# A change to a kernel

A Trainium2 kernel in raw Bass. Each change is traced through the code before it is run; then its result is given, and at the end why.

## The inputs

The reference program's inputs, by name, type and shape:

~~~text
x: float32 [8, 128, 512]
ctx_4096: float32 [8, 128, 512]
mask_BxSxS2_bk0: bool [8, 128, 128]
mask_BxSxS2_ff0: float32 [8, 128, 128]
L0_xattn_position_bias: float32 [32, 128, 128]
L0_xattn_ln_weight: float32 [512]
L0_xattn_w_q: float32 [4096, 512]
L0_xattn_w_k: float32 [4096, 512]
L0_xattn_w_v: float32 [4096, 512]
L0_xattn_w_out: float32 [512, 4096]
L0_ffn_W_org: float32 [512, 512]
L0_ffn_lora_down: float32 [8, 512, 64]
L0_ffn_lora_up: float32 [8, 64, 512]
L0_ffn_lora_keys: float32 [8, 128]
L0_ffn_Wq: float32 [128, 512]
L1_xattn_Wq: float32 [512, 512]
L1_xattn_Wk: float32 [512, 128]
L1_xattn_Wv: float32 [512, 128]
L1_xattn_Wo: float32 [512, 512]
L1_ffn_Wq: float32 [64, 512]
L1_ffn_Wr: float32 [48, 64]
L1_ffn_aux_keys: float32 [128, 64]
L1_ffn_aux_values: float32 [128, 512]
L1_ffn_Wvd: float32 [32, 512]
L1_ffn_Wvu: float32 [512, 32]
L1_ffn_Wu1: float32 [128, 512]
L1_ffn_bu1: float32 [128]
L1_ffn_Wu2: float32 [1, 128]
L1_ffn_bu2: float32 [1]
L1_ffn_gate_w1: float32 []
L1_ffn_gate_bias: float32 []
L1_ffn_log_rel: float32 [128]
L2_xattn_conv_w: float32 [1, 2, 7]
L2_xattn_bn_gamma: float32 [1]
L2_xattn_bn_beta: float32 [1]
L2_ffn_W_base: float32 [512, 512]
L2_ffn_b_base: float32 [512]
L2_ffn_W_router: float32 [8, 512]
L2_ffn_lora_A: float32 [8, 16, 512]
L2_ffn_lora_B: float32 [8, 512, 16]
L3_xattn_wq: float32 [512, 4096]
L3_xattn_wk: float32 [512, 1024]
L3_xattn_wv: float32 [512, 1024]
L3_xattn_wo: float32 [4096, 512]
L3_ffn_route_w: float32 [8, 512]
L3_ffn_A: float32 [8, 16, 512]
L3_ffn_Bw: float32 [8, 512, 16]
~~~

## The kernel

This version passes the check below. Parts that the changes do not touch are left out, as marked.

~~~python
import numpy as np
import concourse.bass as bass
from concourse import mybir
from contextlib import ExitStack
F32 = mybir.dt.float32
F32R = mybir.dt.float32r
U8 = mybir.dt.uint8
BF16 = mybir.dt.bfloat16
ALU = mybir.AluOpType
ACT = mybir.ActivationFunctionType
AX = mybir.AxisListType
P = 128
B = 8
D = 512
DC = D // P
# ... lines 16 to 21 left out
def wait(eng, sem, value):
    if not (isinstance(value, int) and value <= 0):
        eng.wait_ge(sem, value)
# ... lines 25 to 32 left out
class Core:
    def __init__(self, nc, ctx):
        self.nc, self.ctx = nc, ctx
        self.held = []
        self.x = self.sb(ctx, "x", [P, B, D])
        self.ident = self.sb(ctx, "ident", [P, P])
        self.neg_half = self.sb(ctx, "neg_half", [P, B])
        self.stats = self.sb(ctx, "stats", [P, B, 6])
# ... lines 41 to 46 left out
        self.psum = ctx.enter_context(nc.psum_tensor("bank", [P, 8, 512], F32))
        self.bank = [self.psum[:, n, :] for n in range(8)]
        self.const_ready = self.sem("const_ready")
        self.stats_done = self.sem("stats_done")
        self.mv_done = self.sem("mv_done")
# ... lines 52 to 69 left out
    def sb(self, ctx, name, shape, dt=F32):
        return ctx.enter_context(self.nc.sbuf_tensor(name, shape, dt))
    def pair(self, ctx, name, shape):
        return (self.sb(ctx, name + "_hi", shape, F32R), self.sb(ctx, name + "_lo", shape, F32R))
    def sem(self, name):
        handle = self.nc.alloc_semaphore(name=name)
        self.held.append(handle)
        return handle
# ... lines 78 to 82 left out
def norm_stage(core, xn, xt, loads, act_first=None, pool_then=None, act_then=None, dve_then=None, banks=B,
               pe_first=None, pe_then=None):
# ... lines 85 to 162 left out
class Handover:
    def __init__(self, core, sem, xn, xt, bank_of, split=True):
        self.core, self.xn, self.xt, self.bank_of = core, xn, xt, bank_of
        self.copied = sem("copied")
# ... lines 167 to 170 left out
        core = self.core
# ... lines 172 to 176 left out
    def spread(self, dve, b):
        core = self.core
        core.statistics(dve, b)
        dve.wait_ge(core.stats_done, B * self.n + b + 1)
        dve.bn_aggr(core.mv[:, b, :], core.stats[:, b, :]).then_inc(core.mv_done, 1)
    def root(self, pool, b):
        core = self.core
# ... lines 184 to 192 left out
        core = self.core
# ... lines 194 to 199 left out
        core = self.core
# ... lines 201 to 206 left out
        core = self.core
        act.wait_ge(core.xt_full, B * self.n + b + 1)
        act.activation(self.xt[0][:, :, b * P:(b + 1) * P], self.columns(b), ACT.Copy).then_inc(core.xt_hi, 1)
    def copy(self, act, b):
        act.wait_ge(self.core.xt_full, B * self.n + b + 1)
        act.activation(self.xt[:, :, b * P:(b + 1) * P], self.columns(b), ACT.Copy).then_inc(self.copied, 1)
    def low(self, dve, b):
        core = self.core
# ... lines 215 to 226 left out
class L0Ffn:
    RING = (0, 1, 4, 5)
    def __init__(self, core, dram, ctx):
        E, R, EC = 8, 64, 4
        self.core, self.dram, self.E, self.R, self.EC = core, dram, E, R, EC
        sb = lambda name, shape, dt=F32: core.sb(ctx, "l0f_" + name, shape, dt)
        sem = lambda name: core.sem("l0f_" + name)
# ... lines 234 to 244 left out
        self.raw = [sb(f"raw{n}", [P, 2, D]) for n in range(self.RAWS)]
        xn = sb("xn", [P, BH, D])
        self.w_org, self.w_up = pair("w_org", [P, DC, D]), pair("w_up", [P, EC, D])
        self.h = pair("h", [P, EC, T])
        self.norm = Handover(core, sem, xn, self.xt, lambda b: core.bank[(6, 7, 2, 3, 4, 5, 6, 7)[b]])
        self.norm.claim()
        self.keys_loaded, self.w_hi, self.by_pool = sem("keys_loaded"), sem("w_hi"), sem("by_pool")
# ... lines 252 to 259 left out
        for name, w in (("L0f_down", self.w_down), ("L0f_org", self.w_org), ("L0f_up", self.w_up)):
            self.pieces += [(name, w, 0, 2, D), (name, w, 2, 2, D)]
# ... lines 262 to 276 left out
    def low(self, pool, n):
        pool.wait_ge(self.w_hi, n + 1)
        pool.tensor_tensor(self.target(n, 1), self.raw_view(n), as_f32(self.target(n, 0)), ALU.subtract
                           ).then_inc(self.core.l1_kv_split if n == 7 else self.by_pool, 1)
    def sync(self, sp):
        sp.dma_start(self.keys[:, :], self.dram["L0f_keys"]).then_inc(self.keys_loaded, 16)
        for n in range(3, 8):
            sp.wait_ge(self.by_pool, n - 2)
            self.load(sp, n)
    def gpsimd(self, pool):
        for n in range(3, 8):
            self.low(pool, n)
# ... lines 289 to 300 left out
    def tensor(self, pe, turn_x, added, first_added):
        core, bank, xt, h, ring = self.core, self.core.bank, self.xt, self.h, self.RING
# ... lines 303 to 316 left out
        pe.wait_ge(self.by_pool, 1)
# ... lines 318 to 320 left out
        pe.wait_ge(self.by_pool, 3)
# ... lines 322 to 340 left out
        pe.wait_ge(self.by_pool, 7)
# ... lines 342 to 354 left out
        core, x, bank, h, ring = self.core, self.core.x, self.core.bank, self.h, self.RING
# ... lines 356 to 395 left out
def l0_layer(core, dram):
    nc, x, bank = core.nc, core.x, core.bank
    core.norms += 1
    core.powers += 1
    with ExitStack() as ctx:
        sb = lambda name, shape, dt=F32: core.sb(ctx, "l0x_" + name, shape, dt)
        pair = lambda name, shape: core.pair(ctx, "l0x_" + name, shape)
        sem = lambda name: core.sem("l0x_" + name)
# ... lines 404 to 407 left out
        with ExitStack() as early:
            lnw, mask_u8 = core.sb(early, "l0x_lnw", [P, D]), core.sb(early, "l0x_mask_u8", [P, B, P], U8)
# ... lines 410 to 418 left out
        with ExitStack() as early:
            xr = core.sb(early, "l0x_xr", [P, B, D])
        with ExitStack() as early:
            x_sum = core.sb(early, "l0x_x_sum", [P, 4, 2, HALF])
        raw_o, w_o = sb("raw_o", [P, 2, D]), pair("w_o", [P, 2, D])
# ... lines 424 to 484 left out
        with nc.Block() as block:
# ... lines 486 to 909 left out
            def _(dve):
# ... lines 911 to 952 left out
                def add_out(item, b, bk):
                    dve.wait_ge(ring_full, item + b + 1)
                    dve.tensor_tensor(x[:, b, :], x[:, b, :], bank[bk][:, :], ALU.add).then_inc(ring_drained, 1)
# ... lines 956 to 1075 left out
                def period(p, first, last):
# ... lines 1077 to 1082 left out
                    else:
# ... lines 1084 to 1089 left out
                        for m in range(4):
                            add_out(at(p, "out"), 2 * m, OUT_BANKS[2 * m % 4])
                            add_out(at(p, "out"), 2 * m + 1, OUT_BANKS[(2 * m + 1) % 4])
# ... lines 1093 to 1096 left out
                    if last:
                        last_step()
                        return
                    step_odd(p, first)
                def last_step():
                    add_bias(LAST, 1, lambda: copy_probs(LAST - 1))
                    heads_low(LAST - 1, 0)
                    normalise(LAST, 1)
                    rank_round(N - 2, ROUNDS)
                    rank_end(N - 2)
                    copy_probs(LAST)
                    heads_low(LAST, 1)
                def add_last(b):
                    dve.wait_ge(ring_full, OUT_LAST + b + 1)
                    dve.tensor_tensor(x[:, b, :], x[:, b, :], bank[last_bank(b)][:, :], ALU.add).then_inc(ring_drained, 1)
                    dve.wait_ge(ring_drained, ADDED + b)
                    ffn.norm.spread(dve, b)
                pairs(period, dve)
                for b in range(BH):
                    add_last(b)
                norm = ffn.norm
                norm.low(dve, 0)
                norm.low(dve, 1)
                add_last(4)
                norm.low(dve, 2)
                norm.low(dve, 3)
                add_last(5)
                add_last(6)
                add_last(7)
                for b in range(BH, B):
                    norm.low(dve, b)
                def rank_on(b):
                    if b == 0:
                        rank_start(N - 1)
                        rank_round(N - 1, 0)
                    if b < ROUNDS:
                        rank_round(N - 1, b + 1)
                    elif b == ROUNDS:
                        rank_end(N - 1)
                ffn.vector(dve, rank_on)
L1_GROUPS, L1_QUERIES, L1_DIM = 8, 4, 16
def l1_layer(core, dram, ahead, ffn):
    nc, x, bank, psum = core.nc, core.x, core.bank, core.psum
    KV, G, HD = L1_GROUPS, L1_QUERIES, L1_DIM
    COLS, COL_TILES = 32, 4
    QUADS, ROWS, PARTS, KEY_PARTS = 4, 32, (0, 1, 0), (0, 0, 1)
# ... lines 1143 to 1148 stand in the diff
    core.norms += 1
    core.powers += 1
    with ExitStack() as ctx:
        sb = lambda name, shape, dt=F32: core.sb(ctx, "l1x_" + name, shape, dt)
        pair = lambda name, shape: core.pair(ctx, "l1x_" + name, shape)
        sem = lambda name: core.sem("l1x_" + name)
        raw_loaded, w_hi, w_ready = sem("raw_loaded"), sem("w_hi"), sem("w_ready")
        q = core.cin
        kd = sb("kd", [P, QUADS, 2, T], F32R)
        w_o = pair("w_o", [P, G, D])
        v = sb("v", [P, B, KV, COLS])
        with ExitStack() as early:
            xt = [core.pair(early, f"l1x_xt{half}", [P, DC, HALF]) for half in range(2)]
            kt = core.pair(early, "l1x_kt", [P, T])
            vt = core.sb(early, "l1x_vt", [P, T])
        probs_t = [sb(f"probs_t{n}", [P, KV, G, P]) for n in range(2)]
        probs = [sb(f"probs{n}", [P, KV, P]) for n in range(2)]
        ot, inv = sb("ot", [P, 2, G, P]), sb("inv", [P, G * KV])
# ... lines 1167 to 1172 stand in the diff
        first_hi, first_lo = sem("first_hi"), sem("first_lo")
        kt_full, kt_hi, kt_done, kd_done = sem("kt_full"), sem("kt_hi"), sem("kt_done"), sem("kd_done")
        vt_full, vt_done, v_full, v_done = sem("vt_full"), sem("vt_done"), sem("v_full"), sem("v_done")
        xt_hi, q_full, q_hi, q_done = sem("xt_hi"), sem("q_full"), sem("q_hi"), sem("q_done")
        s_full, top_done, shifted, exp_done = sem("s_full"), sem("top_done"), sem("shifted"), sem("exp_done")
        t_full, t_done = sem("t_full"), sem("t_done")
        pv_full, ot_done, n_full, inv_done, a_done = (sem("pv_full"), sem("ot_done"), sem("n_full"), sem("inv_done"),
                                                      sem("a_done"))
        at_full, at_hi, at_done, o_full, o_done = sem("at_full"), sem("at_hi"), sem("at_done"), sem("o_full"), sem("o_done")
        xt_bank = lambda b: (b + BH) % B
        q_bank = lambda half, g: bank[BH + g if half == 0 else 6 + g % 2]
        in_half = lambda b: slice(b % BH * P, (b % BH + 1) * P)
        half_of = lambda half: slice(half * HALF, (half + 1) * HALF)
        def score_banks(u):
            return psum[:, 2 * (u % 2):2 * (u % 2) + 2, :].rearrange("p r (m k) -> p (r m) k", m=BH)
        with nc.Block() as block:
            @block.sync
            def _(sp):
                sp.dma_start(raw[:, :, :], dram["L1x_wq"]).then_inc(raw_loaded, 16)
                sp.wait_ge(kd_zero, 2)
                sp.wait_ge(kt_done, 2)
                for s, part in enumerate(KEY_PARTS):
                    for j in range(QUADS):
                        for m in range(2):
                            head = slice(j * ROWS + m * HD, j * ROWS + (m + 1) * HD)
                            sp.dma_start(as_f32(kd[s * ROWS + m * HD:s * ROWS + (m + 1) * HD, j, m, :]),
                                         as_f32(kt[part][head, :])
                                         ).then_inc(kd_done, 16)
                sp.wait_ge(w_ready, 1)
                sp.wait_ge(raw_loaded, 16)
                sp.dma_start(raw[:, :, :], dram["L1x_wo"]).then_inc(raw_loaded, 16)
                def stack_queries(b):
                    for s, part in enumerate(PARTS):
                        for j in range(QUADS):
                            sp.dma_start(as_f32(stack[b % 2][s * ROWS:(s + 1) * ROWS, :, j, :]),
                                         as_f32(q[part][j * ROWS:(j + 1) * ROWS, :, b * P:(b + 1) * P])
                                         ).then_inc(stacked[b % 2], 16)
                sp.wait_ge(q_done, G)
                sp.wait_ge(vt_full, 2)
                stack_queries(1)
                for b in range(2, B):
                    if b == BH:
                        sp.wait_ge(q_done, 2 * G)
                        sp.wait_ge(w_ready, 2)
                        ffn.load(sp)
                    sp.wait_ge(s_full, G * (b - 1))
                    stack_queries(b)
                sp.wait_ge(s_full, UNITS)
                sp.dma_start(ahead.rope[:, :, :], dram["L3_rope"]).then_inc(ahead.rope_loaded, 16)
                sp.wait_ge(pv_full, 2 * B - 2)
                for i in range(8):
                    ahead.load(sp, i)
            @block.gpsimd
            def _(pool):
                pool.wait_ge(core.var_done, n_power + 1)
                pool.tensor_tensor(core.rstd[:, :], core.var_eps[:, :], core.neg_half[:, :], ALU.pow
                                   ).then_inc(core.rstd_done, 1)
                pool.wait_ge(core.xn_done, B * (n_norm + 1))
                pool.memset(as_f32(kd[:, QUADS - 1, :, :]), 0.0).then_inc(kd_zero, 1)
                def split_low(n, w):
                    pool.wait_ge(w_hi, n + 1)
                    pool.tensor_tensor(w[1][:, :, :], raw[:, :, :], as_f32(w[0][:, :, :]), ALU.subtract
                                       ).then_inc(w_ready, 1)
                split_low(0, w_q)
# ... lines 1237 to 1243 stand in the diff
                    for half in range(2):
                        for c in range(DC):
                            mm = product(pe, bank[2 * n + half][:, :], [w_kv[s][:, c, n * P:(n + 1) * P] for s in range(2)],
                                         [core.cin[s][:, c, half_of(half)] for s in range(2)], c == 0, c == DC - 1)
                        mm.then_inc(done, 1)
                def transpose_x(b):
                    pe.wait_ge(core.xn_done, B * n_norm + b + 1)
                    for c in range(DC):
                        mm = pe.transpose(bank[xt_bank(b)][:, c * P:(c + 1) * P], xn[:, b, c * P:(c + 1) * P],
                                          core.ident[:, :])
                    mm.then_inc(core.xt_full, 1)
                pe.wait_ge(core.l1_kv_split, 1)
                from_context(0, kt_full)
                for b in range(BH):
                    transpose_x(b)
                from_context(1, vt_full)
                pe.wait_ge(kt_done, 2)
                transpose_x(BH)
                transpose_x(BH + 1)
                pe.wait_ge(vt_done, 2)
                transpose_x(BH + 2)
                transpose_x(BH + 3)
                def query(half, g):
                    for c in range(DC):
                        mm = product(pe, q_bank(half, g)[:, :], [w_q[s][:, c, g * P:(g + 1) * P] for s in range(2)],
                                     [xt[half][s][:, c, :] for s in range(2)], c == 0, c == DC - 1)
                    mm.then_inc(q_full, 1)
                def scores(u):
                    b, g = u // G, u % G
                    tokens = slice(b * P, (b + 1) * P)
                    wait(pe, shifted, u - 1)
                    if b == 0:
                        pe.wait_ge(first_hi, 2 * QUADS * (g + 1))
                        pe.wait_ge(first_lo, QUADS * (g + 1))
                    elif g == 0:
                        pe.wait_ge(stacked[b % 2], LANDED * ((b + 1) // 2))
                    for j in range(QUADS):
                        mm = pe.matmul(bank[2 * (u % 2) + j // 2][:, j % 2 * 2 * P:(j % 2 + 1) * 2 * P]
                                       .rearrange("p (m k) -> p m k", m=2), stack[b % 2][0:STACK, g, j, :],
                                       kd[0:STACK, j, :, tokens], start=True, stop=True)
                    mm.then_inc(s_full, 1)
                def transpose_probs(u):
                    pe.wait_ge(exp_done, u + 1)
                    wait(pe, t_done, u)
                    for m in range(KV):
                        mm = pe.transpose(bank[4 + m // BH][:, (m % BH) * P:(m % BH + 1) * P], probs[u % 2][:, m, :],
                                          core.ident[:, :])
# ... lines 1291 to 1297 stand in the diff
                                       v[:, b, n, :], probs_t[b % 2][:, n, :, :], start=True, stop=True)
                    mm.then_inc(pv_full, 1)
                def turn_back(b):
                    pe.wait_ge(ot_done, b + 1)
                    for g in range(G):
                        for h in range(2):
                            mm = pe.transpose(bank[6 + g // 2][:, (g % 2) * 2 * P + h * P:(g % 2) * 2 * P + (h + 1) * P],
                                              ot[:, h, g, :], core.ident[:, :])
                    mm.then_inc(n_full, 1)
                def transpose_result(b):
                    pe.wait_ge(a_done, b + 1)
                    for g in range(G):
                        mm = pe.transpose(bank[6][:, g * P:(g + 1) * P], a[:, g, :, :].rearrange("p n d -> p (n d)"),
                                          core.ident[:, :])
                    mm.then_inc(at_full, 1)
                def project_out(b, part):
                    pe.wait_ge(at_done, b + 1)
                    for g in range(2 * part, 2 * part + 2):
                        mm = product(pe, bank[7][:, :], [at[s][:, g, :] for s in range(2)],
                                     [w_o[s][:, g, :] for s in range(2)], g == 0, g == G - 1)
                    if part == 1:
                        mm.then_inc(o_full, 1)
                pe.wait_ge(w_ready, 1)
                pe.wait_ge(core.xt_copied, B * n_norm + BH)
                for g in range(G):
                    query(0, g)
                pe.wait_ge(core.xt_copied, B * n_norm + B)
                pe.wait_ge(kd_done, 2 * LANDED)
                pe.wait_ge(q_done, 2)
                scores(0)
                scores(1)
                for half in range(2):
                    for y in range(BH):
                        b = half * BH + y
                        mm = pe.transpose(bank[4 + half][:, y * P:(y + 1) * P], vt[:, b * P:(b + 1) * P], core.ident[:, :])
                    mm.then_inc(v_full, 1)
                pe.wait_ge(q_done, G - 1)
                query(1, 0)
                for u in range(2, UNITS):
                    b, phase = (u - 6) // G, (u - 6) % G
                    live = b >= 0
                    if u == 2:
                        pe.wait_ge(q_done, G)
                        pe.wait_ge(v_done, 2)
                    if u == 6:
                        pe.wait_ge(q_done, 2 * G)
                        pe.wait_ge(w_ready, 2)
                    scores(u)
                    if live and phase == 0:
                        weigh_values(b, 0)
                        weigh_values(b, 1)
                    if live and phase == 1:
                        turn_back(b)
                    if live and phase == 2:
                        transpose_result(b)
                    if live and phase == 3:
# ... lines 1354 to 1358 left out
                    if live and phase == 3:
# ... lines 1360 to 1384 left out
                ffn.tensor(pe, o_done, B)
            @block.scalar
            def _(act):
                act.activation(kd[:, 0:QUADS - 1, :, :].rearrange("p j m t -> p (j m t)"),
                               core.ident[:, 0:1].to_broadcast([P, (QUADS - 1) * 2 * T]), ACT.Copy, scale=0.0
                               ).then_inc(kd_zero, 1)
                act.wait_ge(raw_loaded, 16)
                act.activation(w_q[0][:, :, :], raw[:, :, :], ACT.Copy).then_inc(w_hi, 1)
                for half in range(2):
                    act.wait_ge(kt_full, half + 1)
                    act.activation(kt[0][:, half_of(half)], bank[half][:, :], ACT.Copy).then_inc(kt_hi, 1)
                def x_high(b):
                    act.wait_ge(core.xt_full, B * n_norm + b + 1)
                    act.activation(xt[b // BH][0][:, :, in_half(b)],
                                   bank[xt_bank(b)][:, :].rearrange("p (c t) -> p c t", c=DC), ACT.Copy).then_inc(xt_hi, 1)
                for b in range(BH):
                    x_high(b)
                for half in range(2):
                    act.wait_ge(vt_full, half + 1)
                    act.activation(vt[:, half_of(half)], bank[2 + half][:, :], ACT.Copy).then_inc(vt_done, 1)
                for b in range(BH, B):
                    x_high(b)
                def query_high(half, g):
                    act.wait_ge(q_full, half * G + g + 1)
                    act.activation(q[0][:, g, half_of(half)], q_bank(half, g)[:, :], ACT.Copy, scale=SCALE
                                   ).then_inc(q_hi, 1)
                def stack_high(g):
                    act.wait_ge(q_hi, g + 1)
                    for s in (0, 2):
                        for j in range(QUADS):
                            act.activation(stack[0][s * ROWS:(s + 1) * ROWS, g, j, :],
                                           as_f32(q[0][j * ROWS:(j + 1) * ROWS, g, 0:P]), ACT.Copy).then_inc(first_hi, 1)
                for g in range(G):
                    query_high(0, g)
                    stack_high(g)
                def copy_probs(u):
                    b, g = u // G, u % G
                    act.wait_ge(t_full, u + 1)
                    wait(act, pv_full, 2 * (b - 1))
                    act.activation(probs_t[b % 2][:, :, g, :], psum[:, 4:6, :].rearrange("p h (m k) -> p (h m) k", m=BH),
                                   ACT.Copy).then_inc(t_done, 1)
                def copy_values(b):
                    act.wait_ge(pv_full, 2 * b + 2)
                    wait(act, n_full, b)
                    act.activation(ot[:, :, :, :], psum[:, 6:8, :].rearrange("p h (g t) -> p h g t", g=G), ACT.Copy
                                   ).then_inc(ot_done, 1)
                def result_high(b):
                    act.wait_ge(at_full, b + 1)
# ... lines 1433 to 1442 stand in the diff
                        query_high(1, 0)
                        act.wait_ge(raw_loaded, 32)
                        act.activation(w_o[0][:, :, :], raw[:, :, :], ACT.Copy).then_inc(w_hi, 1)
                    if 2 <= u <= G:
                        query_high(1, u - 1)
                    if u >= 1:
                        copy_probs(u - 1)
                    if u >= 6 and (u - 6) % G == 0:
                        result_high((u - 6) // G)
                    if u >= 11 and (u - 11) % G == 0:
                        ffn.norm.scale(act, (u - 11) // G)
                copy_probs(UNITS - 1)
                copy_values(B - 1)
                ffn.norm.scale(act, B - 2)
                ffn.copy_query(act, 0)
                ffn.copy_turned(act, 4)
                ffn.copy_turned(act, 5)
                ffn.copy_small(act)
                result_high(B - 1)
                ffn.scalar(act)
            @block.vector
            def _(dve):
                dve.wait_ge(core.stats_done, B * (n_norm + 1))
                for b in range(B):
                    dve.bn_aggr(core.mv[:, b, :], core.stats[:, b, :]).then_inc(core.mv_done, 1)
                dve.wait_ge(core.mv_done, B * (n_norm + 1))
                dve.tensor_scalar_add(core.var_eps[:, :], core.mv[:, :, 1], EPS).then_inc(core.var_done, 1)
                dve.wait_ge(core.rstd_done, n_power + 1)
                for b in range(B):
                    dve.tensor_scalar(xn[:, b, :], core.x[:, b, :], core.mv[:, b, 0:1], core.rstd[:, b:b + 1],
                                      ALU.subtract, ALU.mult).then_inc(core.xn_done, 1)
                for half in range(2):
                    dve.wait_ge(kt_hi, half + 1)
                    dve.tensor_tensor(kt[1][:, half_of(half)], bank[half][:, :], as_f32(kt[0][:, half_of(half)]),
                                      ALU.subtract).then_inc(kt_done, 1)
                for b in range(B):
                    dve.wait_ge(xt_hi, b + 1)
                    dve.tensor_tensor(xt[b // BH][1][:, :, in_half(b)],
                                      bank[xt_bank(b)][:, :].rearrange("p (c t) -> p c t", c=DC),
                                      as_f32(xt[b // BH][0][:, :, in_half(b)]), ALU.subtract).then_inc(core.xt_copied, 1)
                def query_low(half, g):
                    dve.wait_ge(q_hi, half * G + g + 1)
                    dve.scalar_tensor_tensor(q[1][:, g, half_of(half)], q_bank(half, g)[:, :], SCALE,
                                             as_f32(q[0][:, g, half_of(half)]), ALU.mult, ALU.subtract
                                             ).then_inc(q_done, 1)
                def stack_low(g):
                    dve.wait_ge(q_done, g + 1)
                    for j in range(QUADS):
                        dve.tensor_copy(stack[0][ROWS:2 * ROWS, g, j, :], as_f32(q[1][j * ROWS:(j + 1) * ROWS, g, 0:P])
                                        ).then_inc(first_lo, 1)
                for g in range(G):
                    query_low(0, g)
                    stack_low(g)
                def widen_values(half):
                    dve.wait_ge(v_full, half + 1)
                    dve.tensor_copy(v[:, half * BH:(half + 1) * BH, :, 0:HD],
                                    bank[4 + half][:, :].rearrange("p (b n d) -> p b n d", b=BH, n=KV)).then_inc(v_done, 1)
                def shift(u):
                    wait(dve, exp_done, u - 1)
                    dve.wait_ge(s_full, u + 1)
                    dve.tensor_reduce(top[u % 2][:, :], score_banks(u), AX.X, ALU.max).then_inc(top_done, 1)
                    wait(dve, t_full, u - 1)
                    dve.wait_ge(top_done, u + 1)
                    dve.tensor_tensor(probs[u % 2][:, :, :], score_banks(u),
                                      top[u % 2][:, :].rearrange("p (n o) -> p n o", o=1).to_broadcast([P, KV, P]),
                                      ALU.subtract).then_inc(shifted, 1)
                def divide(b):
                    back = psum[:, 6:8, :].rearrange("p h (r e) -> p (h r) e", e=COLS)
                    dve.wait_ge(n_full, b + 1)
                    dve.reciprocal(inv[:, :], back[:, :, HD]).then_inc(inv_done, 1)
                    dve.wait_ge(inv_done, b + 1)
                    wait(dve, at_full, b)
                    dve.tensor_tensor(a[:, :, :, :].rearrange("p g n d -> p (g n) d"), back[:, :, 0:HD],
                                      inv[:, :].rearrange("p (r o) -> p r o", o=1).to_broadcast([P, G * KV, HD]), ALU.mult
                                      ).then_inc(a_done, 1)
                def result_low(b):
                    dve.wait_ge(at_hi, b + 1)
                    dve.tensor_tensor(at[1][:, :, :], bank[6][:, :].rearrange("p (g t) -> p g t", g=G),
                                      as_f32(at[0][:, :, :]), ALU.subtract).then_inc(at_done, 1)
                def add_out(b):
                    dve.wait_ge(o_full, b + 1)
                    dve.tensor_tensor(x[:, b, :], x[:, b, :], bank[7][:, :], ALU.add).then_inc(o_done, 1)
                    dve.wait_ge(o_done, b + 1)
                    ffn.norm.spread(dve, b)
                dve.wait_ge(filled, 1)
                dve.wait_ge(kd_done, 2 * LANDED)
                for u in range(UNITS):
                    shift(u)
                    if u == 0:
                        widen_values(0)
                        widen_values(1)
                    if 1 <= u <= G:
                        query_low(1, u - 1)
                    b, phase = (u - 6) // G, (u - 6) % G
# ... lines 1537 to 1546 stand in the diff
                divide(B - 1)
                result_low(B - 1)
                ffn.square(dve, 0)
                add_out(B - 1)
                ffn.vector(dve)
KV_GROUPS = 8
KV_PIECES = 4
class KeysAhead:
    def __init__(self, core, dram, first):
        self.core, self.dram = core, dram
        self.keys, self.values, self.rope, self.cin, self.raw, self.w = self.hold(first, first, "")
        self.loaded = [core.sem("kv_loaded0"), core.sem("kv_loaded1")]
        self.hi, self.ready = core.sem("kv_hi"), core.sem("kv_ready")
        self.full, self.drained = core.sem("kv_full"), core.sem("kv_drained")
        self.units = [(DC + i, j) for i in range(KV_PIECES) for j in range(4)]
        self.units += [(DC + KV_PIECES + i, j) for i in range(KV_PIECES) for j in range(B)]
        self.made, self.copied, self.turned, self.joined = 0, 0, 0, 0
        self.rope_loaded, self.sines, self.cosines = core.sem("kv_rope_loaded"), core.sem("kv_sines"), core.sem("kv_cosines")
        self.k_joined = core.sem("kv_joined")
        core.held = []
    def hold(self, kept, ctx, suffix):
        core = self.core
        keys = core.sb(kept, "kv_keys" + suffix, [P, KV_GROUPS, T])
        values = core.sb(kept, "kv_values" + suffix, [P, KV_GROUPS, B, P])
        rope = core.sb(kept, "kv_rope" + suffix, [P, 2, P])
        cin = core.pair(ctx, "kv_ctx" + suffix, [P, DC, T])
        raw = [core.sb(ctx, f"kv_raw{j}" + suffix, [P, DC, 2 * P]) for j in range(2)]
        w = [core.pair(ctx, f"kv_w{j}" + suffix, [P, DC, 2 * P]) for j in range(2)]
        return keys, values, rope, cin, raw, w
    def hold_cross(self, ctx):
        self.cross = [self.core.sb(ctx, f"kv_cross{j}", [P, HALF]) for j in range(2)]
    def ends(self, item):
        return sum(1 for i, _ in self.units if i <= item)
    def flat_raw(self, i):
        return self.raw[i % 2][:, :, :].rearrange("p c d -> p (c d)")
    def target(self, i, s):
        if i < DC:
            return self.cin[s][:, i, :]
        return self.w[i % 2][s][:, :, :].rearrange("p c d -> p (c d)")
    def load(self, sp, i):
        wait(sp, self.ready, i - 1)
        if i < DC:
            sp.dma_start(self.flat_raw(i), self.dram["ctx_t"][:, i, :]).then_inc(self.loaded[i % 2], 16)
        else:
            sp.dma_start(self.raw[i % 2][:, :, :], self.dram["L3_kv"][i - DC, :, :, :]).then_inc(self.loaded[i % 2], 16)
    def high(self, act, i):
        act.wait_ge(self.loaded[i % 2], 16 * (i // 2 + 1))
# ... lines 1594 to 1616 left out
    def drain(self, act, count, first_bank=6):
        for u in range(self.copied, self.copied + count):
# ... lines 1619 to 1628 left out
        self.copied += count
# ... lines 1630 to 1657 left out
class L1Ffn:
# ... lines 1659 to 1662 left out
    ROUTE_BANKS, ATTN_BANKS, TURN_BANKS, AUX_BANKS = (5, 7), (2, 4), (2, 0), (4, 5, 3, 2)
    def __init__(self, core, dram, ctx, ahead):
        BOT, RD, SLOTS, VB = self.BOT, self.RD, self.SLOTS, self.VB
        self.core, self.dram, self.ahead = core, dram, ahead
        sb = lambda name, shape, dt=F32: core.sb(ctx, "l1f_" + name, shape, dt)
        self.th, self.route = sb("th", [P, T]), sb("route", [P, B, SLOTS])
        self.rest, self.attn, self.attn_t = sb("rest", [P, B, SLOTS]), sb("attn", [P, B, SLOTS]), sb("attn_t", [P, T])
        sb("gap", [P, 1344])
        self.xn = sb("xn", [P, B, D])
        self.xt = ahead.keys[:, KV_GROUPS // 2:KV_GROUPS, :]
        self.w_q, self.w_r, self.keys = sb("w_q", [P, DC, BOT]), sb("w_r", [BOT, RD]), sb("keys", [BOT, SLOTS])
        self.values, self.w_vd, self.w_vu = sb("values", [P, DC, SLOTS]), sb("w_vd", [P, DC, VB]), sb("w_vu", [VB, D])
        self.w_u1, self.w_u2, self.consts = sb("w_u1", [P, DC, P]), sb("w_u2", [P, 1]), sb("consts", [P, 4])
        self.log_rel, self.ones = sb("log_rel", [P, 1, SLOTS]), sb("ones", [P, P])
        self.q, self.z, self.rq = sb("q", [BOT, T]), sb("z", [P, T]), sb("rq", [RD, T])
        self.rk, self.vd, self.table = sb("rk", [RD, SLOTS]), sb("vd", [VB, SLOTS]), sb("table", [SLOTS, D])
        self.top8, self.top, self.total = sb("top8", [P, B, self.TOPK]), sb("top", [P, B]), sb("total", [P, B])
        self.lv, self.lsum, self.u, self.gate = sb("lv", [P, B]), sb("lsum", [P, 1]), sb("u", [P, B]), sb("gate", [P, B])
        self.grow = core.grow
        self.names = (("L1f_wq", self.w_q), ("L1f_wu1", self.w_u1), ("L1f_wr", self.w_r), ("L1f_keys", self.keys),
                      ("L1f_values", self.values), ("L1f_wvd", self.w_vd), ("L1f_wvu", self.w_vu),
                      ("L1f_wu2", self.w_u2), ("L1f_consts", self.consts), ("L1f_log_rel", self.log_rel))
    def hold_semaphores(self):
        core = self.core
        sem = lambda name: core.sem("l1f_" + name)
        self.norm = Handover(core, sem, self.xn, self.xt, lambda b: core.bank[(0, 1, 2, 3, 1, 2, 1, 1)[b]], False)
        self.loaded, self.ones_done = sem("loaded"), sem("ones_done")
        self.by_dve, self.by_act = sem("by_dve"), sem("by_act")
        self.small_full, self.small_done = sem("small_full"), sem("small_done")
        self.table_full, self.table_done = sem("table_full"), sem("table_done")
        self.q_full, self.q_done, self.rq_full, self.rq_done = sem("q_full"), sem("q_done"), sem("rq_full"), sem("rq_done")
        self.z_full, self.z_done, self.gelu_done = sem("z_full"), sem("z_done"), sem("gelu_done")
        self.squared, self.th_done = sem("squared"), sem("th_done")
        self.route_full, self.attn_full = sem("route_full"), sem("attn_full")
        self.route_done, self.top8_done, self.rest_done = sem("route_done"), sem("top8_done"), sem("rest_done")
        self.attn_step, self.attn_read, self.top_done = sem("attn_step"), sem("attn_read"), sem("top_done")
        self.exp_done, self.t_full, self.t_done = sem("exp_done"), sem("t_full"), sem("t_done")
        self.aux_full, self.aux_read = sem("aux_full"), sem("aux_read")
        self.learned_full, self.var_done, self.lv_done = sem("learned_full"), sem("var_done"), sem("lv_done")
        self.lsum_done, self.gate_step = sem("lsum_done"), sem("gate_step")
        self.tanh_in, self.tanh_out = sem("tanh_in"), sem("tanh_out")
        self.grown, self.y_done = sem("grown"), sem("y_done")
    def part(self, half):
        return slice(half * HALF, (half + 1) * HALF)
    def batches(self, half):
        return slice(half * BH, (half + 1) * BH)
# ... lines 1709 to 1717 stand in the diff
    def query(self, pe, half):
        if half == 0:
            pe.wait_ge(self.by_dve, BH)
        else:
            pe.wait_ge(self.by_act, BH)
            pe.wait_ge(self.rq_done, 1)
        for c in range(DC):
            mm = product(pe, self.core.bank[0][0:self.BOT, :], [self.w_q[:, c, :]], [self.xt[:, c, self.part(half)]],
                         c == 0, c == DC - 1)
        mm.then_inc(self.q_full, 1)
    def hidden(self, pe, half):
        wait(pe, self.z_done, half)
        for c in range(DC):
            mm = product(pe, self.core.bank[3][:, :], [self.w_u1[:, c, :]], [self.xt[:, c, self.part(half)]],
                         c == 0, c == DC - 1)
        mm.then_inc(self.z_full, 1)
    def small(self, pe):
        bank, SLOTS = self.core.bank, self.SLOTS
        product(pe, bank[4][0:self.RD, 0:SLOTS], [self.w_r[:, :]], [self.keys[:, :]], True, True
                ).then_inc(self.small_full, 1)
        for c in range(DC):
            mm = product(pe, bank[5][0:self.VB, 0:SLOTS], [self.w_vd[:, c, :]], [self.values[:, c, :]], c == 0,
                         c == DC - 1)
        mm.then_inc(self.small_full, 1)
    def reduce_query(self, pe, half):
        pe.wait_ge(self.q_done, half + 1)
        product(pe, self.core.bank[6 * half][0:self.RD, :], [self.w_r[:, :]], [self.q[:, self.part(half)]], True, True
                ).then_inc(self.rq_full, 1)
    def routes(self, pe, half):
        pe.wait_ge(self.small_done, 2)
        pe.wait_ge(self.rq_done, half + 1)
        for y in range(BH):
            b = half * BH + y
            mm = product(pe, self.core.bank[self.ROUTE_BANKS[half]][:, y * P:(y + 1) * P],
                         [self.rq[:, b * P:(b + 1) * P]], [self.rk[:, :]], True, True)
        mm.then_inc(self.route_full, 1)
    def scores(self, pe, half):
        if half == 1:
            pe.wait_ge(self.table_done, 1)
        else:
            pe.wait_ge(self.by_act, 2)
        for y in range(BH):
            b = half * BH + y
            mm = product(pe, self.core.bank[self.ATTN_BANKS[half]][:, y * P:(y + 1) * P],
                         [self.q[:, b * P:(b + 1) * P]], [self.keys[:, :]], True, True)
        mm.then_inc(self.attn_full, 1)
# ... lines 1764 to 1921 left out
        core, x, u, gate, lv, lsum, consts = self.core, self.core.x, self.u, self.gate, self.lv, self.lsum, self.consts
# ... lines 1923 to 1967 left out
def l2_attention(core, dram, ahead):
    nc, x, bank = core.nc, core.x, core.bank
# ... lines 1970 to 1974 left out
    with ExitStack() as ctx:
        sb = lambda name, shape, dt=F32: core.sb(ctx, "l2x_" + name, shape, dt)
        sem = lambda name: core.sem("l2x_" + name)
        xn, xt = sb("xn", [P, B, D]), sb("xt", [P, DC, T])
# ... lines 1979 to 1994 left out
        norm_stage(core, xn, xt, loads, banks=6, pe_first=lambda pe: ahead.multiply(pe, 2), act_first=keys_before,
                   pool_then=lambda pool: ahead.low(pool, 6), pe_then=lambda pe: ahead.multiply(pe, 1))
# ... lines 1997 to 2180 left out
def routed_ffn(core, dram, name, top_k, softmax, base, scaling, out=None, ahead=None):
    nc, x, bank = core.nc, core.x, core.bank
    E, R = 8, 16
    with ExitStack() as ctx:
        sb = lambda n, shape, dt=F32: core.sb(ctx, name + "_" + n, shape, dt)
        sem = lambda n: core.sem(name + "_" + n)
        xn, xt = sb("xn", [P, B, D]), sb("xt", [P, DC, T])
        w_a, w_b = sb("w_a", [P, DC, P + E]), sb("w_b", [P, D])
        p, wide, wide2 = sb("p", [P, B, E]), sb("wide", [P, B, E, E]), sb("wide2", [P, B, E, E])
        before = sb("before", [P, 1, E, E])
# ... lines 2191 to 2193 left out
        if base:
            w_base, bias = sb("w_base", [P, DC, D]), sb("bias", [P, D])
# ... lines 2196 to 2207 left out
        h_done, t_full, t_done, o_full, o_read, biased = (sem("h_done"), sem("t_full"), sem("t_done"), sem("o_full"),
# ... lines 2209 to 2213 left out
        with nc.Block() as block:
# ... lines 2215 to 2241 left out
            def _(pe):
# ... lines 2243 to 2267 left out
                for b in range(B):
# ... lines 2269 to 2273 left out
                    product(pe, bank[3 + b % 3][:, :], [ht[:, b * P:(b + 1) * P]], [w_b[:, :]], not base, True
                            ).then_inc(o_full, 1)
# ... lines 2276 to 2293 left out
            def _(dve):
# ... lines 2295 to 2341 left out
                for b in range(B):
                    if ahead and b >= 2:
                        ahead.rotate(dve, 1)
                    dve.wait_ge(o_full, b + 1)
# ... lines 2346 to 2351 left out
class L3Ffn:
# ... lines 2353 to 2356 left out
    def __init__(self, core, dram, ctx, out):
        E, R = self.E, self.R
        self.core, self.dram, self.out = core, dram, out
        sb = lambda n, shape, dt=F32: core.sb(ctx, "l3f_" + n, shape, dt)
        sem = lambda n: core.sem("l3f_" + n)
        self.xt, xn = sb("xt", [P, DC, T]), sb("xn", [P, BH, D])
        self.w_a, self.w_b = sb("w_a", [P, DC, P + E]), sb("w_b", [P, D])
        self.before, self.p = sb("before", [P, 1, E, E]), sb("p", [P, B, E])
# ... lines 2365 to 2367 left out
        self.norm = Handover(core, sem, xn, self.xt, lambda b: core.bank[4 + b % 2], False)
        self.loaded, self.made, self.before_done = sem("loaded"), sem("made"), sem("before_done")
        self.a_full, self.step, self.h_done = sem("a_full"), sem("step"), sem("h_done")
        self.t_full, self.t_done, self.o_full, self.o_read = sem("t_full"), sem("t_done"), sem("o_full"), sem("o_read")
        self.stored = sem("stored")
    def columns(self, first, count, part):
        bank = self.core.bank[self.A_BANKS[first]]
# ... lines 2375 to 2385 left out
        E, before = self.E, self.before
# ... lines 2387 to 2390 left out
    def reduce(self, pe, b):
        pe.wait_ge(self.loaded, 32)
        pe.wait_ge(self.norm.copied, b + 1)
# ... lines 2394 to 2402 left out
    def expand(self, pe, b):
        pe.wait_ge(self.t_done, b // BH + 1)
        wait(pe, self.o_read, b - 2)
        pe.matmul(self.core.bank[self.OUT_BANKS[b % 3]][:, :], self.ht[:, b * P:(b + 1) * P], self.w_b[:, :],
                  start=True, stop=True).then_inc(self.o_full, 1)
# ... lines 2408 to 2411 left out
    def vector(self, dve):
        core, x, E, R = self.core, self.core.x, self.E, self.R
# ... lines 2414 to 2445 left out
        for b in range(B):
            dve.wait_ge(self.o_full, b + 1)
            dve.tensor_tensor(x[:, b, :], x[:, b, :], core.bank[self.OUT_BANKS[b % 3]][:, :], ALU.add
                              ).then_inc(self.o_read, 1)
def l3_layer(core, dram, ahead, out):
    nc, x, bank = core.nc, core.x, core.bank
    GROUPS, G = 8, 4
    HP = P // 2
    SCALE = 1.0 / float(np.sqrt(P))
    with ExitStack() as ctx:
        sb = lambda name, shape, dt=F32: core.sb(ctx, "l3x_" + name, shape, dt)
        pair = lambda name, shape: core.pair(ctx, "l3x_" + name, shape)
        sem = lambda name: core.sem("l3x_" + name)
        heads = [pair("heads01", [P, 2, T]), pair("heads23", [P, 2, T])]
        probs = [sb("probs0", [P, B, P]), sb("probs1", [P, B, P])]
        w_q1, w_o = pair("w_q1", [P, 2, DC, P]), pair("w_o", [P, 2, D])
# ... lines 2462 to 2481 left out
        with ExitStack() as ctx1:
            xn = core.sb(ctx1, "l3x_xn", [P, B, D])
# ... lines 2484 to 2521 left out
        with nc.Block() as block:
# ... lines 2523 to 2580 left out
            def _(pe):
# ... lines 2582 to 2680 left out
                def turn_x(b):
                    wait(pe, ffn.norm.copied, b - 1)
# ... lines 2683 to 2782 left out
            def _(dve):
# ... lines 2784 to 2820 left out
                def add_out(at, batches, first_bank):
                    for n, b in enumerate(batches):
                        dve.wait_ge(ring_full, at + n + 1)
                        dve.tensor_tensor(x[:, b, :], x[:, b, :], bank[(first_bank + n) % 4][:, :], ALU.add
                                          ).then_inc(ring_drained, 1)
# ... lines 2826 to 2846 left out
                def turn(g, first, last):
# ... lines 2848 to 2851 left out
                    else:
                        add_out(ring_at(g, "out23a"), range(BH), 0)
                    step(G * g + 1, 1, ring_at(g, "q2"), rope_at(g, "q2"), 0, True, True, first)
                    if not first:
                        add_out(ring_at(g, "out23b"), range(BH, B), 2)
                    step(G * g + 2, 2, ring_at(g, "q3"), rope_at(g, "q3"), 2, True, True)
                    add_out(ring_at(g, "out01a"), range(BH), 0)
                    step(G * g + 3, 3, ring_at(g, "q0"), rope_at(g, "q0"), 0, not last, True)
                    add_out(ring_at(g, "out01b") - (2 if last else 0), range(BH, B), 0 if last else 2)
# ... lines 2861 to 2863 left out
                for b in range(B):
# ... lines 2865 to 2867 left out
                    ffn.norm.spread(dve, b)
# ... lines 2869 to 2872 left out
        core = Core(nc, ctx)
# ... lines 2874 to 2894 left out
def laid_out(inputs):
# ... lines 2896 to 2898 left out
    got["ctx_t"] = chunks(a["ctx_4096"].reshape(T, D).T)
    got["mask_b_q"] = a["mask_BxSxS2_bk0"].transpose(1, 0, 2)
    got["L0_xattn_position_bias"] = a["L0_xattn_position_bias"]
    got["L0_xattn_ln_weight"] = np.broadcast_to(a["L0_xattn_ln_weight"], (P, D))
# ... lines 2903 to 2905 left out
    got["L0_o"] = a["L0_xattn_w_out"].T.reshape(16, 2, P, D).transpose(0, 2, 1, 3)
    got["L0f_wq"] = chunks(a["L0_ffn_Wq"].T)
    got["L0f_keys"] = a["L0_ffn_lora_keys"].T
    got["L0f_down"] = chunks(a["L0_ffn_lora_down"].transpose(1, 0, 2).reshape(D, -1))
    got["L0f_org"] = chunks(a["L0_ffn_W_org"].T)
    got["L0f_up"] = chunks(a["L0_ffn_lora_up"].reshape(-1, D))
    got["L1x_wq"] = chunks(a["L1_xattn_Wq"].reshape(D, 8, 4, 16).transpose(0, 2, 1, 3).reshape(D, D))
    got["L1x_wkv"] = chunks(np.concatenate([a["L1_xattn_Wk"], a["L1_xattn_Wv"]], axis=1))
    got["L1x_wo"] = chunks(a["L1_xattn_Wo"].reshape(8, 4, 16, D).transpose(1, 0, 2, 3).reshape(D, D))
# ... lines 2915 to 2925 left out
    got["l2f_a"] = chunks(np.concatenate([a["L2_ffn_lora_A"].reshape(P, D), a["L2_ffn_W_router"]]).T)
    got["l2f_b"] = a["L2_ffn_lora_B"].transpose(0, 2, 1).reshape(P, D)
    got["l2f_base"] = chunks(a["L2_ffn_W_base"].T)
    got["l2f_bias"] = np.broadcast_to(a["L2_ffn_b_base"], (P, D))
    got["l3f_a"] = chunks(np.concatenate([a["L3_ffn_A"].reshape(P, D), a["L3_ffn_route_w"]]).T)
    got["l3f_b"] = a["L3_ffn_Bw"].transpose(0, 2, 1).reshape(P, D)
# ... lines 2932 to 2938 left out
    got["L3_o"] = a["L3_xattn_wo"].reshape(16, 2, P, D).transpose(0, 2, 1, 3)
# ... lines 2940 to 2944 left out
def kernel(**inputs):
# ... lines 2946 to 2951 left out
    out = nc.dram_tensor("out_dram", (B, P, D), F32, kind="ExternalOutput").ap()
# ... lines 2953 to 2955 left out
~~~

## The check

Each version is built for the chip and then run in the instruction-level simulator with its race detector on. The run must end, and the outputs must be finite and agree with the reference within bounds. A version can fail by a data race, a semaphore race, a deadlock, NaN or inf, wrong values, a read of memory that it has not written, or a refusal by the build. The simulator fills memory that was never written with NaN and refuses most reads of bytes that still belong to an earlier tile. The race detector takes semaphore waits and drains, with what follows from them, as order. Queue order serves between TensorE's matmuls and transposes, except in the row-tile case below; on another engine it does not order a compute instruction's write after an earlier compute instruction's read, whatever the distance. It also counts as data races, when nothing orders them, two engines on one PSUM bank and 32-partition quadrant, reads included; two matmuls from different row tiles of one tiling mode into one bank and quadrant; and two Pool instructions in which different Q7 cores both read or both write the same 16 partitions, the cores being counted from each operand's start partition. A wait on an engine's compute instruction covers its earlier compute instructions. Most reads of SBUF or PSUM bytes last written under another tensor's name are refused, padding included.

## Change 1, to the kernel above

~~~diff
--- before.py
+++ after.py
@@ -1143,6 +1143,7 @@
     STACK = ROWS * len(PARTS)
     LANDED = 16 * QUADS * len(PARTS)
     UNITS = B * G
+    BY_POOL = B - 2
     SCALE = 1.0 / float(np.sqrt(HD))
     w_kv = core.l1_wkv
     n_norm, n_power = core.norms, core.powers
@@ -1167,6 +1168,7 @@
         a, at = sb("a", [P, G, KV, HD]), pair("at", [P, G, P])
         top = [sb(f"top{n}", [P, KV]) for n in range(2)]
         xn, w_q, raw = sb("xn", [P, B, D]), pair("w_q", [P, DC, D]), sb("raw", [P, DC, D])
+        projected, copied = sb("projected", [P, 2, D]), sem("copied")
         stack = [sb("stack0", [P, G, QUADS, P], F32R), core.stack_kept]
         ffn.norm.claim()
         filled, kd_zero, stacked = sem("filled"), sem("kd_zero"), [sem("stacked0"), sem("stacked1")]
@@ -1237,7 +1239,10 @@
                 pool.memset(v[:, :, :, :], 1.0).then_inc(filled, 1)
                 split_low(1, w_o)
                 pool.wait_ge(q_full, 2 * G)
-                ffn.gpsimd(pool)
+                def add_out(b):
+                    pool.wait_ge(copied, b + 1)
+                    pool.tensor_tensor(x[:, b, :], x[:, b, :], projected[:, b % 2, :], ALU.add).then_inc(o_done, 1)
+                ffn.gpsimd(pool, add_out, BY_POOL)
             @block.tensor
             def _(pe):
                 def from_context(n, done):
@@ -1291,7 +1296,7 @@
                     mm.then_inc(t_full, 1)
                 def weigh_values(b, h):
                     pe.wait_ge(t_done, G * b + G)
-                    wait(pe, at_done if h == 0 else o_done, b)
+                    wait(pe, at_done if h == 0 else copied if b <= BY_POOL else o_done, b)
                     for j in range(COL_TILES):
                         n = COL_TILES * h + j
                         mm = pe.matmul(bank[6 + h][j * COLS:(j + 1) * COLS, :].rearrange("p (g t) -> p g t", g=G),
@@ -1433,10 +1438,16 @@
                     wait(act, o_full, b)
                     act.activation(at[0][:, :, :], bank[6][:, :].rearrange("p (g t) -> p g t", g=G), ACT.Copy
                                    ).then_inc(at_hi, 1)
+                def copy_out(b):
+                    act.wait_ge(o_full, b + 1)
+                    wait(act, o_done, b - 1)
+                    act.activation(projected[:, b % 2, :], bank[7][:, :], ACT.Copy).then_inc(copied, 1)
                 for u in range(UNITS):
                     act.wait_ge(shifted, u + 1)
                     wait(act, t_full, u - 1)
                     act.activation(probs[u % 2][:, :, :], probs[u % 2][:, :, :], ACT.Exp).then_inc(exp_done, 1)
+                    if u >= 9 and (u - 9) % G == 0:
+                        copy_out((u - 9) // G)
                     if u >= 5 and (u - 5) % G == 0:
                         copy_values((u - 5) // G)
                     if u == 0:
@@ -1537,10 +1548,13 @@
                     if b >= 0:
                         if phase == 0:
                             divide(b)
+                            if b >= 1:
+                                dve.wait_ge(o_done, b)
+                                ffn.norm.spread(dve, b - 1)
                         if phase == 1:
                             result_low(b)
-                        if phase == 3:
-                            add_out(b)
+                dve.wait_ge(o_done, BY_POOL)
+                ffn.norm.spread(dve, BY_POOL - 1)
                 for b in range(BH):
                     ffn.copy_first(dve, b)
                 add_out(B - 2)
@@ -1709,9 +1723,11 @@
     def load(self, sp):
         for name, t in self.names:
             sp.dma_start(t[tuple(slice(None) for _ in t.shape)], self.dram[name]).then_inc(self.loaded, 16)
-    def gpsimd(self, pool):
+    def gpsimd(self, pool, add_first, by_pool):
         pool.memset(self.ones[:, :], 1.0).then_inc(self.ones_done, 1)
         for b in range(B):
+            if b < by_pool:
+                add_first(b)
             self.norm.root(pool, b)
         for i in range(6):
             self.ahead.low(pool, i)
~~~

### Trace

1. Hunks in order.
 - `BY_POOL = B - 2` is 6.
 - New SBUF `projected` [P, 2, D] in F32, 4096 bytes per partition, and new semaphore `copied`.
 - Pool: `add_out(b)` waits `copied`, adds `projected[:, b % 2, :]` into `x[:, b, :]`, and increments `o_done`. It is passed to `ffn.gpsimd`.
 - PE: `weigh_values` with h = 1 waits `copied` for b <= 6, otherwise `o_done`, before it writes bank 7.
 - ScalarE: `copy_out(b)` copies bank 7 to `projected` and is called at u = 9, 13, ....
 - DVE: `add_out` at phase 3 is removed. At phase 0 a wait on `o_done` and `spread(b - 1)` are added. After the loop come a wait for 6 and `spread(5)`.
 - `L1Ffn.gpsimd` calls `add_first(b)` before `root(b)` for b < 6.

2. Space and legality. `projected` adds 4 KiB per partition. The total cannot be formed because many allocations are left out. Pool takes two SBUF inputs and an SBUF output. PSUM is read by ScalarE only, so the rule that GpSimd cannot touch PSUM is kept. All operands are F32 of shape [128, 512]. These are legal.

3. Do the `copy_out` trips number six? With UNITS = 8 * 4 = 32, `u >= 9 and (u - 9) % G == 0` gives u = 9, 13, 17, 21, 25, 29, so b = 0..5. Pool's `add_first` runs for b = 0..5, matching.

4. Is a slot of `projected` overwritten too early? `copy_out(2)` at u = 17 has `wait(act, o_done, b - 1)`, value 1, so Pool's add of batch 0 has finished with slot 0. `copy_out(5)` waits for 4, so add 3 is done with slot 1. `copied` follows each write before Pool reads it. This closes.

5. Bank 7. `weigh_values(1, 1)` waits `copied` >= 1, after ScalarE read the output of batch 0. `weigh_values(6, 1)` waits 6, covering `copy_out(5)`. `weigh_values(7, 1)` waits `o_done` >= 7, where six increments come from Pool and the seventh from DVE's `add_out(6)`. Could the increments interleave? DVE executes `dve.wait_ge(o_done, BY_POOL)` before `add_out(B - 2)`, so all six Pool increments precede its own. The mixed counter is ordered.

6. Is there a cycle at u = 9? ScalarE runs `exp(9)`, `copy_out(0)`, `copy_values(1)`, then `copy_probs(8)`. The first needs `o_full` 1, which PE gives at its phase 3 of u = 9. `copy_values(1)` already stood ahead of `copy_probs(8)` and needs `pv_full` 4, from PE at u = 10, past that phase. So `copy_out(0)` asks for nothing later than its neighbour did. PE's weigh at u = 10 needs `copied` 1, given just before `copy_values(1)`. No cycle appears in the printed lines; PE lines 1354 to 1358 are left out.

7. DVE at u = 10: b = 1, phase 0: `divide(1)` needs `n_full` 2 from PE at u = 11, whose `scores(11)` needs `shifted` 10, already given by `shift(9)`. Then `o_done` >= 1, met by Pool from `copied` 1. `spread(0)` follows. ScalarE's `scale(0)` at u = 11 sits after a wait for `shifted` 12, which DVE raises after that spread. This is consistent.

8. How many spreads run? The body is `b, phase = (u - 6) // G, (u - 6) % G`, with phase 0 at u = 6, 10, 14, 18, 22, 26, 30, giving b = 0..6. The condition is `if b >= 1`, with no upper cap, so the spreads are for batches 0 at u = 10, 1 at 14, 2 at 18, 3 at 22, 4 at 26, and 5 at u = 30 (b = 6). After the loop, `ffn.norm.spread(dve, BY_POOL - 1)` is `spread(5)` again. Batch 5 is therefore spread twice.

9. Does the second `spread(5)` stay ordered? It calls `core.statistics(dve, b)`, whose body is left out; the partner wait `dve.wait_ge(core.stats_done, B * self.n + b + 1)` counts one increment per batch. After the first `spread(5)` the count is already 8n + 6. The second spread's wait for 8n + 6 therefore passes at once, and `bn_aggr` reads `core.stats[:, 5, :]` with no wait on the statistics instruction just issued to write it. The Trainium skill's VectorE page states that the DRAIN does not make a same-engine read-after-write safe and that a semaphore is needed. Nothing else stands between the two.

10. Is the earlier read safe against that rewrite? Between the two spreads `shift(31)` waits `top_done` >= 32, set by a DVE instruction issued after the first `bn_aggr(5)`, which covers it. That write-after-read closes; the read-after-write of step 9 does not.

11. Consequences for counts. After the second spread `stats_done` is 8n + 7 and `mv_done` is one high. `spread(6)` waits for 8n + 7, already met, so its `bn_aggr` also reads unordered, and likewise `spread(7)`. The body of `root` is left out; if it waits on `mv_done` per batch, `root(6)` could start before `mv[:, 6, :]` is written. The second `bn_aggr(5)` also rewrites `mv[:, 5, :]`, with no visible wait for its consumer. The surplus can only let waits pass early, so it gives no hang.

12. Ranking. The slots, bank 7, `o_done` and the order of the queues close. The double spread of batch 5 is certain on every schedule, and its first unordered pair is the statistics write and the `bn_aggr` read on DVE. The increments of `stats_done` all come from one engine in order, so a data race is a better description than a semaphore race. A space refusal remains possible but cannot be shown. The forecast is a data race on `core.stats`.

Verdict before the run: it fails with a data race (chance of passing: 4 in 100).

### Result

The version failed with a data race.

~~~text
RaceCondition: Single-core race (core 0)
READ(stats) without proper synchronization with prior op WRITE(stats) which is DVE instruction #1710, but this READ is only synchronized with DVE instructions through #1707.
Prior Instruction I-5209 : DVE BNStats wait:S[l1x_o_done]>=6 out=[dt.float32@stats_set+30:[[48, 128], [1, 6]]] in=[dt.float32@x_set+2560:[[4096, 128], [1, 512]]]  update:S[stats_done]++1
Current Instruction I-5211 : DVE BNStatsAggregate wait:S[stats_done]>=30 out=[dt.float32@mv_set+10:[[16, 128], [1, 2]]] in=[dt.float32@stats_set+30:[[48, 128], [1, 6]]]  update:S[mv_done]++1
~~~

## Trying a fix

Steps 8 and 9 found this: `stats` offset 30 is batch 5, and `stats_done` >= 30 is 8n + 6 with n = 3, so read I-5211 is ordered only through DVE #1707, not write #1710. One spread must go; the loop's, at u = 30, already suffices.

~~~diff
--- before.py
+++ after.py
@@ -1554,6 +1554,4 @@
                         if phase == 1:
                             result_low(b)
-                dve.wait_ge(o_done, BY_POOL)
-                ffn.norm.spread(dve, BY_POOL - 1)
                 for b in range(BH):
                     ffn.copy_first(dve, b)
~~~

Batches 0 to 5 are then spread once each in the loop, and 6 and 7 by `add_out`, so `stats_done` and `mv_done` again count one per batch. The loop's wait for `o_done` >= 6 at u = 30 still precedes `add_out(6)`, which keeps the mixed counter ordered. No space or semaphore is added. The risk is a fault in the left-out tail that the early stop hid; the printed lines show none, so a pass is likely. Chance of passing: 87 in 100.

The patched version passed the check.

The pass confirms that one spread per batch leaves the check nothing to report, in the order or in the space; the patched version was not run on a chip. The patch cures the fault, because each wait on `stats_done` again counts its own batch's statistics. It gives up only the redundant tail pair, and the move of six adds to Pool stays. No other printed place repeats the slip.

## Why change 1 failed

The rule that decides is the check's: between a VectorE write and a later VectorE read of the same bytes there must be order from a semaphore wait or a drain. Step 9 words the Trainium skill's VectorE page more strictly than it stands, since in its measurements one intervening VectorE instruction also removed the stale read; here none intervenes. A wait gives the order only if it cannot pass before the write, or a later compute instruction of the same engine, has finished. Before the change, `add_out` issued `spread` once per batch, so each count was exact.

A chip is likely harmed (not run). The second pass over batch 5 recomputes the same statistics. But the surplus lets `spread(6)` and `spread(7)` read freshly written `stats` without an effective wait, and that page measured stale reads in other pairs of consecutive VectorE instructions with no semaphore between them.

The trace in hindsight. Steps 8 and 9 decided it: the hand-run of phase 0 to b = 6, then the wait that was already met. Step 10's cover by `top_done` >= 32 fits the message, which names the read-after-write and not the earlier read.

Step 6 rested on left-out lines for `o_full` at phase 3, step 9 on the left-out body of `statistics`, and step 11 on the left-out body of `root`. The message bears step 9 out: its BNStats instruction adds one to `stats_done`. The patched version's pass settles the doubts of steps 2, 4, 5 and 6 for the check: space, slots, bank 7 and the queue order. Step 5's ordering survives the deletion through the in-loop `dve.wait_ge(o_done, b)` at b = 6. The surplus counts of step 11 are gone in the patched version.

To carry over. When per-item work moves into a loop with a tail after it, list the items both cover. A repeated item shifts a semaphore that counts one increment per item, so the wait of its second pass and those of later items can pass early.
